# A change to a kernel

A Trainium2 kernel in Tile for eight cores. Each change is traced through the code before it is run; then its result is given, and at the end why.

## The inputs

From the reference program:

~~~python
kernel_name = 'mk_rec_standalone_d1_rec_r8_a6d737'
~~~

The reference program's inputs, by name, type and shape, before any split over the cores:

~~~text
r_x: bfloat16 [1024, 50, 300]
r_label_embedding: bfloat16 [1024, 200, 300]
L0_rec_w1: bfloat16 [300, 8]
L0_rec_b1: bfloat16 [8]
L0_rec_w2: bfloat16 [8, 1]
L0_rec_w3: bfloat16 [300, 8]
L0_rec_b3: bfloat16 [8]
L0_rec_w4: bfloat16 [8, 1]
L0_rec_w5: bfloat16 [600, 300]
L0_rec_b5: bfloat16 [300]
L0_rec_w6: bfloat16 [300, 300]
L0_rec_b6: bfloat16 [300]
L0_rec_w7: bfloat16 [44850, 300]
L0_rec_b7: bfloat16 [300]
L0_rec_w8: bfloat16 [600, 300]
L0_rec_b8: bfloat16 [300]
L0_rec_v: bfloat16 [300, 4]
~~~

## The kernel

This version passes the check below.

~~~python
import numpy as np
import ml_dtypes
import concourse.bass as bass
from concourse import mybir
from concourse.masks import make_identity
dt = mybir.dt
BF = dt.bfloat16
F32 = dt.float32
OP = mybir.AluOpType
AF = mybir.ActivationFunctionType
AX = mybir.AxisListType
S8 = ("core_a", "core_b", "hbm")
GROUPS = [list(range(8))]
E = 300
T, R = 6, 8
PAD = -4294967295.0
SPLIT = [(4, 6), (3, 10)] + [(3, 12)] * 3 + [(4, 9), (5, 6), (6, 6)]
PIECES = ((0, 3), (3, 6), (6, 8))
QC = ((0, 1), (2, 3))
def input_shard_spec():
    return {"r_x": (S8, None, None), "r_label_embedding": (S8, None, None)}
def _tables():
    blocks = []
    for jb in range(38):
        lo, hi = 1 + R * jb, min(R * jb + R, 299)
        j0 = min(lo, 292)
        for ib in range(50):
            i0 = T * ib
            if i0 >= hi:
                continue
            blocks.append((i0, j0, lo, hi))
    assert len(blocks) <= 1024
    idx = np.zeros((8, 128, 4 + T), np.int32)
    msk = np.zeros((8, 128, T, R), np.float32)
    for n in range(1024):
        c, p = n % 8, n // 8
        i0, j0, lo, hi = blocks[n] if n < len(blocks) else (0, 1, 1, 0)
        idx[c, p, 0], idx[c, p, 1], idx[c, p, 8], idx[c, p, 9] = i0, j0, E + i0, E + j0
        for a in range(T):
            i = i0 + a
            idx[c, p, 2 + a] = i * (599 - i) // 2 + j0 - i - 1
            for t in range(R):
                j = j0 + t
                if lo <= j <= hi and i < j:
                    msk[c, p, a, t] = 1.0
    assert idx.min() >= 0 and idx[:, :, 2:8].max() + R <= 44850
    return idx, msk
def kernel(tc, ins, outs):
    nc = tc.nc
    x, lab, w7 = ins["r_x"], ins["r_label_embedding"], ins["L0_rec_w7"]
    W = {k: ins["L0_rec_" + k] for k in ("w1", "b1", "w2", "w3", "b3", "w4", "w5", "b5", "w6", "b6", "b7", "w8", "b8", "v")}
    idx_np, msk_np = _tables()
    idx_d = nc.inline_tensor(idx_np, name="pair_idx")
    msk_d = nc.inline_tensor(msk_np, name="pair_msk")
    cst = np.zeros((128, 128 + 128), np.float32)
    for p in range(128):
        cst[p, (p % 16) * 8:(p % 16) * 8 + 8] = 1.0
        cst[p, 128 + (p % 8) * 16 + p // 8] = 1.0
    cst_d = nc.inline_tensor(cst.astype(ml_dtypes.bfloat16), name="sel_cst")
    bm_np = np.zeros((100, 6), np.float32)
    bm_np[:50, 0] = 1.0
    bm_np[50:, 1] = 1.0
    for k in range(2):
        for h in range(2):
            bm_np[16 * (k + 1) * h:16 * (k + 1) * (h + 1), 2 + 2 * k + h] = 1.0
    bm_d = nc.inline_tensor(bm_np, name="half_msk")
    hdr = [nc.dram_tensor(f"h_all{q}", [len(QC[q]), E, 256], BF) for q in range(2)]
    with (
        tc.sbuf_pool(name="const", bufs=1) as cp,
        tc.sbuf_pool(name="work", bufs=2) as wk,
        tc.psum_pool(name="ps", bufs=1) as pp,
    ):
        mine = [cp.tile([16, hi - lo, 200], BF, name=f"mine{lo}") for lo, hi in PIECES]
        every = [nc.dram_tensor(f"res_all{lo}", [8, hi - lo, 16, 200], BF) for lo, hi in PIECES]
        frs = [cp.tile([128, E], BF, name=f"fr{s}") for s in range(8)]
        with (
            tc.collective(
                replica_groups=GROUPS,
                shared_outs=[h[:, :, :] for h in hdr] + [f[:] for f in frs] + [e[:, :, :, :] for e in every],
                sems=11 + len(PIECES),
            ) as cc,
        ):
            _body(tc, nc, cc, cp, wk, pp, x, lab, w7, W, idx_d, msk_d, cst_d, bm_d, hdr, mine, every, frs, outs)
def _body(tc, nc, cc, cp, wk, pp, x, lab, w7, W, idx_d, msk_d, cst_d, bm_d, hdr, mine, every, frs, outs):
    V, A, G, P, SP = nc.vector, nc.scalar, nc.gpsimd, nc.tensor, nc.sync
    big = lambda nm: wk.tile([128, 25, E], BF, name=nm, tag="big", bufs=4)
    def psum(shape, dtype, nm, tag="mm", bufs=3):
        return pp.tile(shape, dtype, name=nm, tag=tag, bufs=bufs)
    xq = []
    def load_x(q, parts):
        xt = big(f"xt{q}")[0:100, 0:16, :]
        for lo, hi in parts:
            d = SP.dma_start(out=xt[:, lo:hi, :], in_=x[32 * q + 2 * lo:32 * q + 2 * hi].rearrange("(g t) n e -> (t n) g e", t=2))
        xq.append(xt)
        return d
    w13 = cp.tile([100, 2, 3, 8], BF, name="w13")
    w24 = cp.tile([128, 2, 8], BF, name="w24")
    b13 = cp.tile([64, 2, 8], BF, name="b13")
    it = cp.tile([128, 4 + T], dt.int32, name="it")
    row = lambda k: W[k].rearrange("t o -> (t o)")[None, :].to_broadcast([128, 8]) if len(W[k].shape) == 2 else W[k][None, :].to_broadcast([128, 8])
    with nc.allow_non_contiguous_dma(reason="small weights"):
        for h, a in enumerate(("w1", "w3")):
            A.dma_start(out=w13[:, h], in_=W[a][:, :].rearrange("(c p) t -> p c t", p=100))
        A.dma_start(out=w24[:, 0], in_=row("w2"))
        load_x(0, ((0, 8), (8, 16)))
        SP.dma_start(out=w24[:, 1], in_=row("w4"))
        load_x(1, ((0, 16),))
        pid = G.partition_id()
        G.dma_start(out=it[:], in_=idx_d[bass.ds(pid, 1), :, :].rearrange("a p n -> (a p) n"))
        for h in range(2):
            for k, a in enumerate((("b1", "w2"), ("b3", "w4"))[h]):
                G.dma_start(out=b13[32 * h:32 * h + 32, k], in_=row(a)[0:32])
    bm = cp.tile([100, 6], F32, name="bm")
    SP.dma_start(out=bm[:], in_=bm_d[:, :])
    w5 = cp.tile([100, 6 * E + 28], BF, name="w5")
    SP.dma_start(out=w5[:, 0:6 * E].rearrange("p (c e) -> p c e", c=6), in_=W["w5"][:, :].rearrange("(c p) e -> p c e", p=100))
    load_x(2, ((0, 16),))
    br = cp.tile([9, 100], BF, name="br")
    for k, b in enumerate(("b5", "b6", "b7")):
        SP.dma_start(out=br[3 * k:3 * k + 3, :], in_=W[b][:].rearrange("(c e) -> c e", c=3))
    load_x(3, ((0, 16),))
    mk = cp.tile([128, T, R], F32, name="mk")
    pid2 = SP.partition_id()
    SP.dma_start(out=mk[:], in_=msk_d[bass.ds(pid2, 1), :, :, :].rearrange("a p n m -> (a p) n m"))
    cs = cp.tile([128, 256], BF, name="cs")
    SP.dma_start(out=cs[:], in_=cst_d[:, :])
    b8 = cp.tile([1, E], BF, name="b8")
    SP.dma_start(out=b8[:], in_=W["b8"][:].rearrange("(o e) -> o e", o=1))
    sel = cs[:, 0:128]
    gat = cs[:, 128:256].rearrange("p (g b) -> p g b", g=8)
    w6 = cp.tile([100, 3, E], BF, name="w6")
    w8 = cp.tile([100, 6, E], BF, name="w8")
    lts = []
    st = {}
    def load_label(s_, gate):
        lt = big(f"lt{s_}")
        for lo, hi in ((0, 13), (13, 25)):
            d = SP.dma_start(out=lt[:, lo:hi, :], in_=lab[16 * s_:16 * (s_ + 1), :, :].rearrange("b (g k) u -> (b g) k u", g=8)[:, lo:hi, :])
            if lo == 0:
                tc.add_manual_dep(d.ins, gate.ins.name, mybir.DependencyInfo(mybir.DependencyClass.Sync, mybir.DependencyReason.DATA), reason="keep the DMA queues short for the exchanges")
        lts.append(lt)
    with tc.manual_schedule():
        warm = cp.tile([128, 256], BF, name="warm")
        V.memset(warm[:], 0.0)
        ones = cp.tile([1, 128], BF, name="ones")
        V.memset(ones[:], 1.0)
        ident = cp.tile([128, 128], BF, name="ident")
        make_identity(nc, ident[:])
        idf = cp.tile([100, 100], F32, name="idf")
        make_identity(nc, idf[:])
        V.memset(w5[:, 6 * E:], 0.0)
        xTs = [cp.tile([100, 828], BF, name=f"xT{k}") for k in range(6)]
        for xT in xTs:
            V.memset(xT[:, 800:], 0.0)
        tl = cp.tile([1, 8], F32, name="tl")
        A.activation(tl[:], ones[0:1, 0:8], AF.Exp)
        scb = psum([128, 64, 2, 2], F32, "scb", "res", 1)
        scs = scb[:]
        pw_ = psum([128, 256], F32, "pwarm", "acc", 2)
        def busy(n):
            for _ in range(n):
                P.matmul(pw_[:], lhsT=warm[:, 0:128], rhs=warm[:, 0:256], start=True, stop=True)
        busy(18)
        def mask_ops(q):
            Q = q // 2
            nf = len(QC[Q])
            xu = xq[q].bitcast(dt.uint16)
            if q == QC[Q][0]:
                st["am", Q] = wk.tile([100, 32], F32, name="am")
                st.setdefault(("zz", Q), None)
                if st["zz", Q] is None:
                    st["zz", Q] = wk.tile([100, 2, 64], F32, name="zz")
            am, zz = st["am", Q], st["zz", Q]
            mm = wk.tile([100, 16, 284], dt.uint16, name="mm", tag="prod")
            flat = mm[:].rearrange("p g n -> p (g n)")
            m1, m2, m3, m4 = [flat[:, 16 * o:16 * (o + n)].rearrange("p (g n) -> p g n", g=16) for o, n in ((0, 150), (150, 76), (226, 38), (264, 20))]
            m1h = [lambda e, g=g: e.tensor_tensor(out=m1[:, g], in0=xu[:, g, 0:150], in1=xu[:, g, 150:300], op=OP.bitwise_or) for g in (slice(0, 8), slice(8, 16))]
            if q != 2:
                m1h[1](G)
            if q == 3:
                m1h[0](G)
            yield
            if q < 3:
                m1h[0](V)
            if q == 2:
                yield
            if q == 2:
                m1h[1](V)
                yield
            V.tensor_tensor(out=m2, in0=m1[:, :, 0:76], in1=m1[:, :, 74:150], op=OP.bitwise_or)
            yield
            V.tensor_tensor(out=m3, in0=m2[:, :, 0:38], in1=m2[:, :, 38:76], op=OP.bitwise_or)
            yield
            V.tensor_tensor(out=m4, in0=m3[:, :, 0:20], in1=m3[:, :, 18:38], op=OP.bitwise_or)
            yield
            V.tensor_scalar(m4, m4, 0x7FFF, None, op0=OP.bitwise_and)
            yield
            o = 16 * (q - QC[Q][0])
            V.tensor_reduce(out=am[:, o:o + 16], in_=m4, axis=AX.X, op=OP.max)
            yield
            if q == QC[Q][-1]:
                n = 16 * nf
                V.tensor_scalar(zz[:, 1, 0:2 * n].rearrange("p (h g) -> p h g", h=2), am[:, None, 0:n].to_broadcast([100, 2, n]), 0.0, PAD, op0=OP.is_equal, op1=OP.mult)
            yield
        def step(gen, n=1):
            for _ in range(n):
                next(gen, None)
        pbds = [cp.tile([100, 4, 144 * len(QC[q])], BF, name=f"pbd{q}") for q in range(2)]
        ms = [mask_ops(q) for q in range(4)]
        for q in range(2):
            V.memset(pbds[q][:], 0.0)
        step(ms[0], 1)
        step(ms[1], 1)
        vi = cp.tile([128, T * 4], BF, name="vi")
        vj = cp.tile([128, R * 4], BF, name="vj")
        off = lambda k: bass.IndirectOffsetOnAxis(ap=it[:, k:k + 1], axis=0)
        G.indirect_dma_start(out=vi[:], out_offset=None, in_=W["v"][:, :], in_offset=off(0))
        G.indirect_dma_start(out=vj[:], out_offset=None, in_=W["v"][:, :], in_offset=off(1))
        wt = [cp.tile([128, R, E], BF, name=f"wt{a}") for a in range(T)]
        def load_w7(a):
            st["w7", a] = G.indirect_dma_start(out=wt[a][:].rearrange("p r e -> p (r e)"), out_offset=None, in_=w7[:, :], in_offset=off(2 + a))
        for a in range(4):
            load_w7(a)
        gp = cp.tile([128, T, R, 4], F32, name="gp")
        sela = cp.tile([128, 128, 8], BF, name="sela")
        gg = cp.tile([128, T, R], F32, name="gg")
        def pair_tables():
            vj4 = vj[:].rearrange("p (r c) -> p r c", c=4)
            for a in range(T):
                G.tensor_tensor(out=gp[:, a], in0=vj4, in1=vi[:, None, a * 4:(a + 1) * 4].to_broadcast([128, R, 4]), op=OP.mult)
        def make_sela():
            st["sela"] = G.tensor_copy(sela[:], ident[:, :, None].to_broadcast([128, 128, 8]))
        def pair_g():
            V.tensor_reduce(out=gg[:], in_=gp[:], axis=AX.X, op=OP.add)
            V.tensor_tensor(out=gg[:], in0=gg[:], in1=mk[:], op=OP.mult)
        todo = {0: [], 1: [], 2: []}
        for a_ in range(T):
            for t_ in range(R):
                todo[1 if t_ in (3, 4, 6) or (t_ in (1, 5) and a_ > 2) else 0].append((a_, t_))
        def scale(eng, n):
            for _ in range(min(n, len(todo[eng]))):
                a, t = todo[eng].pop(0)
                o, sc = wt[a][:, t, :], gg[:, a, t:t + 1]
                if eng == 2:
                    G.tensor_scalar(o, o, sc, None, op0=OP.mult)
                elif eng == 1:
                    A.activation(o, o, AF.Copy, scale=sc)
                else:
                    V.tensor_scalar(o, o, sc, None, op0=OP.mult)
        wab = cp.tile([100, 3, 2, 2], BF, name="wab")
        bz = cp.tile([64, 1], F32, name="bz")
        bT = cp.tile([100, 9], F32, name="bT")
        def score_weights():
            wp = cp.tile([100, 3, 2, 8], F32, name="wp")
            ws = cp.tile([100, 3, 2], F32, name="ws")
            V.tensor_tensor(out=wp[:], in0=w13[:].rearrange("p h c t -> p c h t"), in1=w24[0:100, None].to_broadcast([100, 3, 2, 8]), op=OP.mult)
            V.tensor_reduce(out=ws[:], in_=wp[:], axis=AX.X, op=OP.add)
            V.tensor_copy(wab[:, :, :, 0], ws[:])
            V.tensor_tensor(out=wab[:, :, :, 1], in0=ws[:], in1=wab[:, :, :, 0], op=OP.subtract)
        def score_bias():
            bp = cp.tile([64, 8], F32, name="bp")
            V.tensor_tensor_reduce(out=bp[:], in0=b13[:, 0], in1=b13[:, 1], scale=1.0, scalar=0.0, op0=OP.mult, op1=OP.add, accum_out=bz[:])
        def bias_T():
            pbt = psum([100, 9], BF, "pbt")
            P.transpose(pbt[:], br[:], ident[0:9, 0:9])
            V.tensor_copy(bT[:], pbt[:])
        def tr(u, cs_=range(3)):
            q, hf = u // 2, u % 2
            for c in cs_:
                pt = psum([100, 8, 100], BF, "pt", *(("acc", 2) if c == 1 else ("tp", 2)))
                if c == 2:
                    busy(2)
                for g in range(8):
                    P.transpose(pt[:, g, :], xq[q][:, 8 * hf + g, c * 100:(c + 1) * 100], ident[0:100, 0:100])
                xT = xTs[3 * hf + c][:, 0:800].rearrange("p (g m) -> p g m", g=8)
                if c == 1 and u not in (2, 3):
                    V.tensor_copy(xT, pt[:])
                else:
                    A.copy(xT, pt[:])
        def score(u):
            for g in range(8):
                for c in range(3):
                    P.matmul(scs[:, 8 * u + g], lhsT=xTs[3 * (u % 2) + c][:, g * 100:g * 100 + 128], rhs=wab[:, c].rearrange("p h l -> p (h l)"), start=(c == 0), stop=(c == 2), skip_group_check=True)
        def zsum(Q):
            n = 16 * len(QC[Q])
            if ("zz", Q) not in st:
                st["zz", Q] = wk.tile([100, 2, 64], F32, name="zz")
            V.tensor_reduce(out=st["zz", Q][:, 0, 0:2 * n].rearrange("p (h g) -> p g h", h=2), in_=scs[0:100, 16 * QC[Q][0]:16 * QC[Q][0] + n], axis=AX.X, op=OP.add)
        def z0(Q):
            nf = len(QC[Q])
            n = 32 * nf
            zz = st["zz", Q]
            zt = psum([64, 2, 100], F32, "zt")
            for k in range(2):
                P.transpose(zt[0:n, k, :], zz[:, k, 0:n], idf[:])
            s = wk.tile([64, 100], F32, name="s")
            A.activation(s[0:n], zt[0:n, 0, :], AF.Exp, bias=bz[0:n])
            st["s", Q] = s, zt
        def z1(Q):
            n = 32 * len(QC[Q])
            s, zt = st["s", Q]
            s2 = wk.tile([64, 2, 50], F32, name="s2")
            nm = wk.tile([64, 2], F32, name="nm")
            for t in range(2):
                V.tensor_tensor_reduce(out=s2[0:n, t], in0=zt[0:n, 1, 50 * t:50 * t + 50], in1=s[0:n, 50 * t:50 * t + 50], scale=-1.0, scalar=3.0e38, op0=OP.add, op1=OP.min, accum_out=nm[0:n, t:t + 1])
            pe = wk.tile([64, 2, 50], F32, name="pe")
            sm = wk.tile([64, 2], F32, name="sm")
            for t in range(2):
                A.activation(pe[0:n, t, :], s2[0:n, t], AF.Exp, scale=-1.0, bias=nm[0:n, t:t + 1], accum_out=sm[0:n, t:t + 1])
            st["pe", Q] = pe, sm
        def z2(Q):
            n = 32 * len(QC[Q])
            pe, sm = st["pe", Q]
            rs = wk.tile([64, 2], F32, name="rs")
            V.reciprocal(rs[0:n], sm[0:n])
            pb = wk.tile([64, 2, 50], BF, name="pb")
            V.tensor_tensor(out=pb[0:n], in0=pe[0:n], in1=rs[0:n, :, None].to_broadcast([n, 2, 50]), op=OP.mult)
            st["pb", Q] = pb
        def z3(Q):
            nf = len(QC[Q])
            n = 32 * nf
            pb = st["pb", Q]
            ptr = psum([100, 64], BF, "ptr")
            P.transpose(ptr[:, 0:n], pb[0:n].rearrange("p t n -> p (t n)"), ident[0:n, 0:n])
            pv = pbds[Q][:].rearrange("p j (i x) -> p j i x", x=36)
            for t in range(2):
                V.tensor_scalar(pv[:, :, :, 2 * t:2 * t + 2], ptr[:, 0:n].rearrange("p (h j i) -> p j i h", h=2, j=4), bm[:, t:t + 1], None, op0=OP.mult)
        def pool_q(Q):
            ni = 4 * len(QC[Q])
            pq = psum([128, E], F32, "pq")
            for i in range(ni):
                for j in range(4):
                    g = ni * j + i
                    P.matmul(pq[32 * j:32 * j + 32, :], lhsT=pbds[Q][:, j, 32 * i:32 * i + 32], rhs=xq[QC[Q][g // 16]][:, g % 16, :], start=(i == 0), stop=(i == ni - 1), tile_position=(0, 32 * j), skip_group_check=True)
            qs = wk.tile([128, E], BF, name="qs")
            A.copy(qs[:], pq[:])
            st["qs", Q] = qs
        def q_tr(Q):
            nf = len(QC[Q])
            qs = st["qs", Q]
            pt = psum([100, 3, 128], BF, "qt")
            for c in range(3):
                P.transpose(pt[:, c, :], qs[:, c * 100:(c + 1) * 100], ident[:])
            qT = wk.tile([100, 2, 3, 64], BF, name="qT")
            pv = pt[:].rearrange("p c (j y h) -> p h c j y", j=4, h=2)
            for h in range(2):
                V.tensor_copy(qT[:, h, :, 0:32 * nf].rearrange("p c (j y) -> p c j y", j=4), pv[:, h, :, :, 0:8 * nf])
            st["qT", Q] = qT
        hTs = [cp.tile([100, 3, 64], BF, name=f"hT{h}") for h in range(2)]
        def dense_h(Q, mid=lambda: None):
            dense_mm(Q)
            dense_out(Q, mid)
        def dense_mm(Q):
            n = 32 * len(QC[Q])
            qT = st["qT", Q]
            ph = st["ph", Q] = psum([128, 3, 64], F32, "ph")
            for c in range(3):
                for k in range(6):
                    P.matmul(ph[:, c, 0:n], lhsT=w5[:, k * E + c * 100:k * E + c * 100 + 128], rhs=qT[:, k // 3, k % 3, 0:n], start=(k == 0), stop=(k == 5))
        def dense_out(Q, mid=lambda: None):
            nf = len(QC[Q])
            n = 32 * nf
            ph = st["ph", Q]
            hq = cp.tile([100, nf, 3, 32], BF, name=f"hq{Q}")
            V.tensor_tensor(out=hq[:].rearrange("p f c b -> p c f b"), in0=ph[0:100, :, 0:n].rearrange("p c (f b) -> p c f b", f=nf), in1=bT[:, 0:3, None, None].to_broadcast([100, 3, nf, 32]), op=OP.add)
            inc = cc.remote_dma_broadcast_einops(hdr[Q][:, :, :].rearrange("f (c p) (r b) -> f c p r b", c=3, r=8), hq[:], remote_sem=cc.sems[Q], repeat="R p f c b -> S f c p R b")
            mid()
            cc.wait_inc(cc.sems[Q], inc, acquire=[hdr[Q][:, :, :]])
            A.copy(hTs[Q][:, :, 0:n].rearrange("p c (f b) -> p f c b", f=nf), hq[:])
        hab = {}
        def expand(k):
            src = hdr[k // 2][:, :, :].rearrange("f e n -> (f e) n")
            ha = cp.tile([128, T, 256], BF, name=f"ha{k}")
            hb = cp.tile([128, R, 256], BF, name=f"hb{k}")
            o = (8, 9) if k % 2 else (0, 1)
            st["ha", k] = G.indirect_dma_start(out=ha[:].rearrange("p t b -> p (t b)"), out_offset=None, in_=src, in_offset=off(o[0]))
            G.indirect_dma_start(out=hb[:].rearrange("p t b -> p (t b)"), out_offset=None, in_=src, in_offset=off(o[1]))
            hab[k] = ha, hb
        xas = {}
        def make_xa(s_, a):
            q, hf = s_ // 2, s_ % 2
            ha, hb = hab[q]
            xa = wk.tile([128, R, 128], BF, name="xa", bufs=8)
            bv = hb[:].rearrange("p t (r f b) -> p t r f b", r=8, f=2)[:, :, :, hf, :]
            av = ha[:].rearrange("p t (r f b) -> p t r f b", r=8, f=2)[:, :, :, hf, :]
            V.tensor_tensor(out=xa[:].rearrange("p t (r b) -> p t r b", r=8), in0=bv, in1=av[:, a:a + 1].to_broadcast([128, R, 8, 16]), op=OP.mult)
            xas[s_, a] = xa
        tr(0)
        score_weights()
        tr(1)
        step(ms[0], 2)
        score(0)
        tr(2)
        step(ms[0], 5)
        score(1)
        tr(3)
        score_bias()
        step(ms[1], 2)
        score(2)
        tr(4, (0, 1))
        step(ms[1], 5)
        score(3)
        zsum(0)
        tr(4, (2,))
        busy(7)
        step(ms[2], 1)
        z0(0)
        z1(0)
        step(ms[2], 1)
        tr(5, (0,))
        z2(0)
        score(4)
        busy(7)
        z3(0)
        bias_T()
        step(ms[2], 1)
        tr(5, (1,))
        pool_q(0)
        step(ms[2], 2)
        tr(5, (2,))
        q_tr(0)
        busy(2)
        score(5)
        pair_tables()
        step(ms[3], 1)
        dense_mm(0)
        step(ms[2], 3)
        dense_out(0)
        expand(0)
        for a in range(4, T):
            load_w7(a)
        expand(1)
        tr(6, (0, 1))
        pair_g()
        tr(6, (2,))
        scale(0, 5)
        tr(7, (0,))
        scale(1, 1)
        score(6)
        scale(0, 5)
        busy(2)
        tr(7, (1, 2))
        scale(1, 2)
        scale(0, 5)
        busy(2)
        score(7)
        step(ms[3], 2)
        scale(1, 6)
        busy(12)
        make_xa(0, 0)
        def cross_mm(s_, a):
            if a == 0:
                st["pf", s_] = psum([128, E], F32, "pf", "acc", 2)
            for t in range(R):
                P.matmul(st["pf", s_][:], lhsT=xas[s_, a][:, t, :], rhs=wt[a][:, t, :], start=(a == 0 and t == 0), stop=(a == T - 1 and t == R - 1))
        def send_f(s_):
            fs = wk.tile([128, E], BF, name="fs")
            A.copy(fs[:], st["pf", s_][:])
            sem = cc.sems[3 + s_]
            inc = cc.remote_dma_broadcast_einops(frs[s_][:], fs[:], remote_sem=sem, rearrange="R (S b) e -> S (R b) e")
            cc.wait_inc(sem, inc, acquire=[frs[s_][:]])
        base = cp.tile([128, E], BF, name="base")
        V.memset(base[:], 0.0)
        def base_bias():
            bTb = cp.tile([100, 3], BF, name="bTb")
            V.tensor_copy(bTb[:], bT[:, 6:9])
            pbo = psum([1, E], F32, "pbo")
            for c in range(3):
                P.matmul(pbo[:], lhsT=bTb[:, c:c + 1], rhs=w8[:, 3 + c, :], start=(c == 0), stop=(c == 2))
            bo = cp.tile([1, E], BF, name="bo")
            V.tensor_tensor(out=bo[:], in0=pbo[:], in1=b8[:], op=OP.add)
            st["bo"] = bo
        def make_base(h):
            f6 = cp.tile([100, 3, 64], BF, name=f"f6{h}")
            pf6 = psum([100, 3, 64], F32, "pf6")
            for c in range(3):
                for k in range(3):
                    P.matmul(pf6[:, c, :], lhsT=w6[:, k, c * 100:(c + 1) * 100], rhs=hTs[h][:, k, :], start=(k == 0), stop=(k == 2))
            V.tensor_tensor(out=f6[:], in0=pf6[:], in1=bT[:, 3:6, None].to_broadcast([100, 3, 64]), op=OP.add)
            st["f6", h] = f6
        def make_base2(h):
            f6 = st["f6", h]
            pbt_ = psum([128, E], F32, "pbase")
            pb = pbt_[64 * h:64 * h + 64, :]
            kw = dict(tile_position=(0, 64 * h), skip_group_check=True)
            for c in range(3):
                P.matmul(pb, lhsT=f6[:, c, :], rhs=w8[:, c, :], start=(c == 0), stop=False, **kw)
            P.matmul(pb, lhsT=ones[:, 0:64], rhs=st["bo"][:], start=False, stop=True, **kw)
            A.copy(base[64 * h:64 * h + 64], pb)
        def out8_a(s_):
            pT = psum([100, 3, 128], F32, "pT")
            for c in range(3):
                P.matmul(pT[:, c, :], lhsT=frs[s_][:, c * 100:(c + 1) * 100], rhs=sel, start=True, stop=True)
            f7 = wk.tile([100, 3, 128], BF, name="f7")
            st["f7i", s_] = A.copy(f7[:], pT[:])
            st["f7", s_] = f7
        def out8_b(s_):
            f7 = st["f7", s_]
            po = psum([128, E], F32, "po")
            P.matmul(po[:], lhsT=sela[:, 16 * s_:16 * s_ + 16, :].rearrange("p b g -> p (b g)"), rhs=base[:], start=True, stop=False)
            for c in range(3):
                P.matmul(po[:], lhsT=f7[:, c, :], rhs=w8[:, 3 + c, :], start=False, stop=(c == 2))
            ob = wk.tile([128, E], BF, name="ob")
            A.copy(ob[:], po[:])
            st["ob", s_] = ob
            st["rr", s_] = wk.tile([128, 25], F32, name="rr", bufs=4)
            st["prod", s_] = wk.tile([128, 16, E], BF, name="prod", tag="prod")
        def lab_pool(s_, lo, hi):
            lt, ob, prod = lts[s_], st["ob", s_], st["prod", s_]
            NA, NP = SPLIT[s_]
            ks = list(range(NA, NA + NP, 2))
            if hi < 9:
                ks = ks[:len(ks) // 2]
            elif lo:
                ks = ks[len(ks) // 2:]
            for k in ks:
                n = min(2, NA + NP - k)
                st["lp", s_, lo] = G.tensor_tensor(out=prod[:, k:k + n, :], in0=lt[:, k:k + n, :], in1=ob[:, None, :].to_broadcast([128, n, E]), op=OP.mult)
        def lab_mul(s_):
            lt, ob, prod = lts[s_], st["ob", s_], st["prod", s_]
            NA = SPLIT[s_][0]
            V.tensor_tensor(out=prod[:, 0:NA, :], in0=lt[:, 0:NA, :], in1=ob[:, None, :].to_broadcast([128, NA, E]), op=OP.mult)
        def lab_ttr(s_, lo, hi):
            lt, ob, rr = lts[s_], st["ob", s_], st["rr", s_]
            for k in range(max(25 - hi, sum(SPLIT[s_])), 25 - lo):
                junk = wk.tile([128, E], BF, name="junk")
                V.tensor_tensor_reduce(out=junk[:], in0=lt[:, k, :], in1=ob[:], scale=1.0, scalar=0.0, op0=OP.mult, op1=OP.add, accum_out=rr[:, k:k + 1])
        def lab_acc(s_, lo, hi):
            prod, rr = st["prod", s_], st["rr", s_]
            for k in range(lo, min(hi, sum(SPLIT[s_]))):
                junk2 = wk.tile([128, E], BF, name="junk2")
                A.activation(junk2[:], prod[:, k, :], AF.Copy, accum_out=rr[:, k:k + 1])
        def fin_a(s_):
            rb = wk.tile([128, 25], BF, name="rb")
            V.tensor_copy(rb[:], st["rr", s_][:])
            st["rb", s_] = rb
        def fin_b(s_):
            rb = st["rb", s_]
            pres = psum([16, 200], F32, "pres", "res", 1)
            st["pres", s_] = pres
            for g in range(8):
                P.matmul(pres[:, g * 25:(g + 1) * 25], lhsT=gat[:, g, :], rhs=rb[:], start=True, stop=True)
        def fin_c(s_):
            pres = st["pres", s_]
            for i, (lo, hi) in enumerate(PIECES):
                if lo <= s_ < hi:
                    A.copy(mine[i][:, s_ - lo, :], pres[:])
                if s_ == hi - 1:
                    sem = cc.sems[11 + i]
                    inc = cc.remote_dma_broadcast_einops(every[i][:, :, :, :], mine[i][:], remote_sem=sem, repeat="R p s f -> S R s p f")
                    cc.wait_inc(sem, inc, acquire=[every[i][:, :, :, :]])
                    SP.dma_start(out=outs[0][:, :].rearrange("(r s p) k -> r s (p k)", p=16, s=8)[:, lo:hi, :], in_=every[i][:, :, :, :].rearrange("r s p k -> r s (p k)"))
        make_xa(0, 1)
        hooks = {}
        for w_, k in ((w6, "w6"), (w8, "w8")):
            d = SP.dma_start(out=w_[:], in_=W[k][:, :].rearrange("(c p) e -> p c e", p=100))
            tc.add_manual_dep(d.ins, st["ha", 0].ins.name, mybir.DependencyInfo(mybir.DependencyClass.Sync, mybir.DependencyReason.DATA), reason="behind the first exchange")
        def hook(s_, a):
            def add(fn):
                hooks[s_, a] = fn
            return add
        @hook(0, 0)
        def _():
            scale(0, 3)
            scale(1, 5)
            make_xa(0, 2)
            make_xa(0, 3)
        @hook(0, 1)
        def _():
            scale(0, 3)
            scale(1, 5)
            make_xa(0, 4)
        @hook(0, 2)
        def _():
            scale(0, 3)
            scale(1, 5)
            make_xa(0, 5)
            load_label(0, st["ha", 1])
        @hook(0, 3)
        def _():
            step(ms[3], 6)
            zsum(1)
        @hook(0, 4)
        def _():
            z0(1)
        @hook(0, 5)
        def _():
            z1(1)
            z2(1)
            base_bias()
        @hook(1, 0)
        def _():
            z3(1)
            make_base(0)
        @hook(1, 1)
        def _():
            pool_q(1)
            make_base2(0)
        @hook(1, 2)
        def _():
            q_tr(1)
        @hook(1, 3)
        def _():
            dense_h(1)
            expand(2)
        @hook(3, 0)
        def _():
            make_base(1)
        @hook(3, 1)
        def _():
            make_base2(1)
        for s_ in range(8):
            nx = s_ + 1 < 8
            for a in range(T):
                cross_mm(s_, a)
                hooks.get((s_, a), lambda: None)()
                if a == 0:
                    if s_ >= 3:
                        fin_a(s_ - 3)
                    if s_ >= 2:
                        lab_ttr(s_ - 2, 6, 25)
                        lab_acc(s_ - 2, 4, 9)
                if a == 1 and s_ >= 3:
                    fin_b(s_ - 3)
                if nx and s_ == 0:
                    if a == 4:
                        make_xa(1, 0)
                    if a == 5:
                        for k in range(1, 4):
                            make_xa(1, k)
                elif s_ == 1 and a == 0:
                    make_xa(1, 4)
                    make_xa(1, 5)
                if nx and a < 4 and s_ > 0:
                    for k in ((0, 1), (2,), (3,), (4,))[a]:
                        make_xa(s_ + 1, k)
                if a == 2 and s_ >= 1:
                    out8_a(s_ - 1)
                    if s_ >= 2:
                        load_label(s_, st["f7i", s_ - 1])
                    if s_ >= 3:
                        fin_c(s_ - 3)
                    if s_ >= 2:
                        lab_acc(s_ - 2, 9, 11)
                if a == 3 and s_ >= 1:
                    out8_b(s_ - 1)
                    if s_ >= 2:
                        lab_acc(s_ - 2, 11, 16)
                    lab_mul(s_ - 1)
                    lab_pool(s_ - 1, 0, 3)
                    lab_ttr(s_ - 1, 0, 1)
                if a == 4 and nx and s_ > 0:
                    make_xa(s_ + 1, 5)
                if a == 4 and s_ >= 1:
                    lab_ttr(s_ - 1, 1, 6 if nx else 10)
                    lab_acc(s_ - 1, 0, 4 if nx else 2)
            send_f(s_)
            if s_ == 0:
                make_sela()
                load_label(1, st["sela"])
            else:
                if s_ == 2:
                    expand(3)
                lab_pool(s_ - 1, 3, 9)
        fin_a(5)
        lab_ttr(6, 10, 25)
        lab_acc(6, 2, 6)
        out8_a(7)
        fin_b(5)
        fin_c(5)
        lab_acc(6, 6, 7)
        out8_b(7)
        lab_acc(6, 7, 25)
        lab_mul(7)
        lab_pool(7, 0, 9)
        lab_ttr(7, 0, 3)
        fin_a(6)
        lab_acc(7, 0, 3)
        fin_b(6)
        fin_c(6)
        lab_ttr(7, 3, 25)
        lab_acc(7, 3, 25)
        fin_a(7)
        fin_b(7)
        fin_c(7)
~~~

## The check

Each version is built for the chip and then run in the instruction-level simulator with its race detector on. The run must end, and the outputs must be finite and agree with the reference within bounds. A version can fail by a data race, a semaphore race, a deadlock, NaN or inf, wrong values, a read of memory that it has not written, or a refusal by the build. The simulator fills memory that was never written with NaN and refuses most reads of bytes that still belong to an earlier tile. Tile gives a tile its slot at its first write; tiles of one tag take their slots in the order in which the code first writes them, while other ready work may be reordered; a deadlock over slots is found when the kernel is built.

## Change 1, to the kernel above

~~~diff
--- before.py
+++ after.py
@@ -14,7 +14,7 @@
 E = 300
 T, R = 6, 8
 PAD = -4294967295.0
-SPLIT = [(4, 6), (3, 10)] + [(3, 12)] * 3 + [(4, 9), (5, 6), (6, 6)]
+SPLIT = [(6, 4), (3, 10)] + [(3, 12)] * 3 + [(4, 9), (5, 6), (6, 6)]
 PIECES = ((0, 3), (3, 6), (6, 8))
 QC = ((0, 1), (2, 3))
 def input_shard_spec():
@@ -149,6 +149,9 @@
         idf = cp.tile([100, 100], F32, name="idf")
         make_identity(nc, idf[:])
         V.memset(w5[:, 6 * E:], 0.0)
+        base = cp.tile([128, E], BF, name="base")
+        V.memset(base[:], 0.0)
+        bTb = cp.tile([100, 3], BF, name="bTb")
         xTs = [cp.tile([100, 828], BF, name=f"xT{k}") for k in range(6)]
         for xT in xTs:
             V.memset(xT[:, 800:], 0.0)
@@ -236,7 +239,7 @@
         todo = {0: [], 1: [], 2: []}
         for a_ in range(T):
             for t_ in range(R):
-                todo[1 if t_ in (3, 4, 6) or (t_ in (1, 5) and a_ > 2) else 0].append((a_, t_))
+                todo[2 if (a_, t_) in ((4, 5), (5, 1), (5, 5)) else 1 if t_ in (3, 4, 6) or (a_, t_) == (4, 1) else 0].append((a_, t_))
         def scale(eng, n):
             for _ in range(min(n, len(todo[eng]))):
                 a, t = todo[eng].pop(0)
@@ -264,6 +267,7 @@
             pbt = psum([100, 9], BF, "pbt")
             P.transpose(pbt[:], br[:], ident[0:9, 0:9])
             V.tensor_copy(bT[:], pbt[:])
+            V.tensor_copy(bTb[:], pbt[:, 6:9])
         def tr(u, cs_=range(3)):
             q, hf = u // 2, u % 2
             for c in cs_:
@@ -394,38 +398,39 @@
         step(ms[0], 5)
         score(1)
         tr(3)
-        score_bias()
         step(ms[1], 2)
         score(2)
-        tr(4, (0, 1))
+        tr(4, (0,))
         step(ms[1], 5)
         score(3)
         zsum(0)
         tr(4, (2,))
-        busy(7)
+        busy(6)
         step(ms[2], 1)
+        score_bias()
         z0(0)
         z1(0)
-        step(ms[2], 1)
+        tr(4, (1,))
         tr(5, (0,))
         z2(0)
-        score(4)
-        busy(7)
+        step(ms[2], 1)
+        busy(6)
         z3(0)
         bias_T()
         step(ms[2], 1)
         tr(5, (1,))
         pool_q(0)
         step(ms[2], 2)
+        score(4)
+        q_tr(0)
+        step(ms[2], 2)
         tr(5, (2,))
-        q_tr(0)
-        busy(2)
-        score(5)
         pair_tables()
         step(ms[3], 1)
         dense_mm(0)
-        step(ms[2], 3)
         dense_out(0)
+        step(ms[2], 2)
+        score(5)
         expand(0)
         for a in range(4, T):
             load_w7(a)
@@ -444,9 +449,10 @@
         scale(0, 5)
         busy(2)
         score(7)
-        step(ms[3], 2)
         scale(1, 6)
+        scale(2, 3)
         busy(12)
+        scale(0, 5)
         make_xa(0, 0)
         def cross_mm(s_, a):
             if a == 0:
@@ -459,11 +465,7 @@
             sem = cc.sems[3 + s_]
             inc = cc.remote_dma_broadcast_einops(frs[s_][:], fs[:], remote_sem=sem, rearrange="R (S b) e -> S (R b) e")
             cc.wait_inc(sem, inc, acquire=[frs[s_][:]])
-        base = cp.tile([128, E], BF, name="base")
-        V.memset(base[:], 0.0)
         def base_bias():
-            bTb = cp.tile([100, 3], BF, name="bTb")
-            V.tensor_copy(bTb[:], bT[:, 6:9])
             pbo = psum([1, E], F32, "pbo")
             for c in range(3):
                 P.matmul(pbo[:], lhsT=bTb[:, c:c + 1], rhs=w8[:, 3 + c, :], start=(c == 0), stop=(c == 2))
@@ -561,45 +563,46 @@
             return add
         @hook(0, 0)
         def _():
-            scale(0, 3)
-            scale(1, 5)
+            scale(1, 3)
             make_xa(0, 2)
             make_xa(0, 3)
         @hook(0, 1)
         def _():
             scale(0, 3)
-            scale(1, 5)
+            scale(1, 4)
             make_xa(0, 4)
         @hook(0, 2)
         def _():
             scale(0, 3)
-            scale(1, 5)
+            scale(1, 3)
             make_xa(0, 5)
             load_label(0, st["ha", 1])
         @hook(0, 3)
         def _():
-            step(ms[3], 6)
+            step(ms[3], 8)
             zsum(1)
         @hook(0, 4)
         def _():
+            base_bias()
+        @hook(0, 5)
+        def _():
             z0(1)
-        @hook(0, 5)
+        @hook(1, 0)
         def _():
             z1(1)
             z2(1)
-            base_bias()
-        @hook(1, 0)
-        def _():
-            z3(1)
             make_base(0)
         @hook(1, 1)
         def _():
-            pool_q(1)
+            z3(1)
             make_base2(0)
         @hook(1, 2)
         def _():
+            pool_q(1)
+        @hook(1, 3)
+        def _():
             q_tr(1)
-        @hook(1, 3)
+        @hook(1, 4)
         def _():
             dense_h(1)
             expand(2)
@@ -620,7 +623,7 @@
                     if s_ >= 2:
                         lab_ttr(s_ - 2, 6, 25)
                         lab_acc(s_ - 2, 4, 9)
-                if a == 1 and s_ >= 3:
+                if a == 3 and s_ >= 3:
                     fin_b(s_ - 3)
                 if nx and s_ == 0:
                     if a == 4:
@@ -638,8 +641,6 @@
                     out8_a(s_ - 1)
                     if s_ >= 2:
                         load_label(s_, st["f7i", s_ - 1])
-                    if s_ >= 3:
-                        fin_c(s_ - 3)
                     if s_ >= 2:
                         lab_acc(s_ - 2, 9, 11)
                 if a == 3 and s_ >= 1:
@@ -649,6 +650,8 @@
                     lab_mul(s_ - 1)
                     lab_pool(s_ - 1, 0, 3)
                     lab_ttr(s_ - 1, 0, 1)
+                if a == 4 and s_ >= 3:
+                    fin_c(s_ - 3)
                 if a == 4 and nx and s_ > 0:
                     make_xa(s_ + 1, 5)
                 if a == 4 and s_ >= 1:
~~~

### Trace

1. Hunks in order.
- `SPLIT[0]` goes from (4, 6) to (6, 4): `prod` and `rr` of s_=0.
- `base` with its memset, and `bTb`, are hoisted; both stay in `cp`.
- `todo`: new partition of the 48 (a, t) scalings, engine 2 now used.
- `bias_T` also writes `bTb` from `pbt`.
- Opening schedule: `score_bias`, `tr(4,(1,))`, `score(4)`, `score(5)` and the `ms[2]` steps move; `busy` counts change.
- `step(ms[3], 2)` goes; `scale(2, 3)` and `scale(0, 5)` appear.
- `base_bias` loses the `bTb` lines.
- Hooks (0,0) to (1,4) are re-dealt: PSUM tag `mm`, `scb`, `cc.sems[1]`.
- `fin_b` moves to a==3 and `fin_c` to a==4: PSUM tag `res`, `mine`, sems 11 and up.

2. SPLIT[0]. Does every column of `rr` get one writer, and every read row of `prod` a writer? `lab_mul(0)` writes rows 0:6. `ks = range(6, 10, 2)` is [6, 8]; `lab_pool(0,0,3)` takes [6] (rows 6, 7) and `lab_pool(0,3,9)` takes [8] (rows 8, 9). `lab_acc` runs k 0..3 at s_=1, then 4..8, then 9, capped by the sum 10. `lab_ttr(0,0,1)` does k=24, (1,6) does 19..23, (6,25) does 10..18. All 25 columns are written, and rows 0..9 precede their reads.

3. `todo`. Engine 2 gets (4,5), (5,1), (5,5). Engine 1 gets t=3,4,6 for six a, plus (4,1): 19. Engine 0 gets five t for each a=0..3 (20), then t=0,2,7 for a=4 and a=5 (6): 26. The total is 48.
Calls on engine 0: 5+5+5, the new 5, then 3 in hook (0,1) and 3 in (0,2): 26. Engine 1: 1+2+6, then 3+4+3: 19. Engine 2: 3. Nothing is left unscaled.

4. Is each piece scaled before `cross_mm(0, a)`, which the loop emits before the hook of the same a? Before the loop engine 0 has done 20, all of a=0..3, and engine 1 has done 9, all of a=0..2. Hook (0,0) does a=3 on engine 1, before `cross_mm(0, 3)`. Hook (0,1) does engine 0's a=4 and engine 1's (4,1), (4,3), (4,4), (4,6). Hook (0,2) does a=5 on both. `cross_mm(0, 4)` comes after hook (0,3). Every product is scaled in time.

5. Is the pool scaling legal and ordered? `G.tensor_scalar(o, o, sc, None, op0=OP.mult)` touches only `wt` and `gg`, both SBUF, so the PSUM ban does not apply. Per partition it reads and writes its own 16-partition share, so the Trainium skill's GPSIMD page's warning about cores reading what a different core wrote is not met. `load_w7(4)` and `load_w7(5)` stand before it, and `pair_g` writes `gg` before; Tile draws those waits. On the G queue it follows `expand(0)` and `expand(1)` and precedes `make_sela`; nothing it needs is behind it on G.

6. `base`, `bTb`. The memset precedes both `make_base2` copies. `V.tensor_copy(bTb[:], pbt[:, 6:9])` reads PSUM at element 6, byte 12, in bf16; the PSUM page lets VectorE read any dtype at element alignment, and one PSUM input is used. The values match those formerly routed through fp32 `bT`. `base_bias` reads `bTb` long afterwards.

7. Mask generators. ms[2] yields: 1 allocate, 2 and 3 the m1 halves, 4 m2, 5 m3, 6 m4, 7 and, 8 reduce, 9 nothing. New steps: 1+1+1+2+2+2 = 9, so the reduce runs. ms[3]: 1 early, then 8 in hook (0,3); m2 through the `zz` write are its steps 2 to 7, all there. `zsum(1)` and `z0(1)` follow.
Tag `prod`, two slots: mm2's first write comes at its step 2, after ms[0] is spent; mm3's at `step(ms[3], 1)`, after ms[1] is spent. `prod` of s_=0 follows mm2's reduce, and that of s_=1 follows hook (0,3). No slot waits on later work.

8. `xTs` reuse. Even u share 0..2, odd u share 3..5. `tr(4,(0,))` follows `score(2)`; `tr(4,(2,))` and `tr(4,(1,))` both precede the moved `score(4)`, and `tr(6)` follows that. `tr(5)` pieces follow `score(3)`, end before `score(5)`, and `tr(7,(0,))` comes after `score(5)`. No stale transposes are read.

9. Can `tr(4,(1,))` after `z1(0)` cycle? Its `acc` slot was held by tr(3)'s c=1 tile, copied out by A earlier; `pw_` keeps the other until `busy(12)`. V runs `z1`'s reduces, which need A's Exp, which needs P's transposes and `bz`. `score_bias()` now stands directly before `z0(0)`, so `bz` is written first. All of these are earlier in code order.

10. Tag `mm`, three slots. Opening: zt, ptr, pbt, pq, qt, ph, unchanged in order. Loop: pbo (0,4) slot a; zt (0,5) b; pf6 (1,0) c; ptr (1,1) a, pbo freed by the `bo` add; pbase b, zt freed by `z1(1)` in hook (1,0); pq (1,2) c, pf6 freed by `f6`; pT a, after z3's reads of ptr; qt (1,3) b; po c; ph (1,4) a. Each freeing reader is emitted before its successor's first write. That closes the deadlock question.

11. Producers for the later hooks. `z3(1)` writes `pbds[1]` at (1,1), `pool_q(1)` reads it at (1,2), `q_tr(1)` uses `qs` at (1,3), `dense_h(1)` uses `qT` at (1,4). `make_base(1)` reads `hTs[1]` at (3,0). `expand(2)` at (1,4) precedes `make_xa(4, 0)` at s_=3. lt2 takes xt2's slot at s_=2, after `pool_q(1)`. `make_base2(0)` needs `st["bo"]`, set at (0,4) after the w8 load was issued. w8 waits on `st["ha", 0]`, which the first cross product needs anyway.

12. Semaphores. `dense_h(1)` still comes between `send_f(0)` and `send_f(1)` with its own `cc.sems[1]`; the increment and wait pairs are unchanged. How `wait_inc` places its waits is not printed.

13. Tag `res`, one slot. `scb`'s last read is `zsum(1)` at (0,3). `fin_b(0)` writes `pres` at s_=3, a=3; `fin_c(0)` copies it at a=4; `fin_b(1)` comes at s_=4, a=3. At s_=7 `fin_c(4)` precedes the tail's `fin_b(5)`. `rb` from `fin_a` at a=0 has two buffers and is read at a=3. Pieces still go out at s_=2, 5, 7, once each.

14. Weighing: no fault was found. The riskiest new access is the pool engine's in-place scaling of `wt[4]` and `wt[5]`, closed by `scale(2, 3)` standing before the loop and after `load_w7` and `pair_g`. The re-dealt `mm` order comes next and closes on the slot walk in step 10. The forecast is that the version passes.

Verdict before the run: it passes the check (chance of passing: 90 in 100).

### Result

The version passed the check.

## Why change 1 passed

A near version read memory that it had not written, or went out of bounds:

~~~text
concourse.bass_interp.WorkerFailure: Worker process crashed during simulation: 1 (exit code 1), 2 (exit code 1), 3 (exit code 1), 4 (exit code 1), 5 (exit code 1), 6 (exit code 1), 7 (exit code 1), 8 (exit code 1)
Worker 1 raised RuntimeError: Attempt to read data for sbuf tensor bz_250 (id: 62) accessed memory that's uninitialized
(The other workers' errors are in this exception's `raised`, and on stderr.)
~~~

From that version to this one:

~~~diff
--- before.py
+++ after.py
@@ -150,4 +150,7 @@
         make_identity(nc, idf[:])
         V.memset(w5[:, 6 * E:], 0.0)
+        base = cp.tile([128, E], BF, name="base")
+        V.memset(base[:], 0.0)
+        bTb = cp.tile([100, 3], BF, name="bTb")
         xTs = [cp.tile([100, 828], BF, name=f"xT{k}") for k in range(6)]
         for xT in xTs:
@@ -265,4 +268,5 @@
             P.transpose(pbt[:], br[:], ident[0:9, 0:9])
             V.tensor_copy(bT[:], pbt[:])
+            V.tensor_copy(bTb[:], pbt[:, 6:9])
         def tr(u, cs_=range(3)):
             q, hf = u // 2, u % 2
@@ -404,11 +408,11 @@
         busy(6)
         step(ms[2], 1)
+        score_bias()
         z0(0)
-        score_bias()
         z1(0)
         tr(4, (1,))
         tr(5, (0,))
         z2(0)
-        score(4)
+        step(ms[2], 1)
         busy(6)
         z3(0)
@@ -417,14 +421,14 @@
         tr(5, (1,))
         pool_q(0)
-        step(ms[2], 1)
+        step(ms[2], 2)
+        score(4)
+        q_tr(0)
+        step(ms[2], 2)
         tr(5, (2,))
-        busy(2)
-        q_tr(0)
-        busy(4)
         pair_tables()
         step(ms[3], 1)
         dense_mm(0)
         dense_out(0)
-        step(ms[2], 4)
+        step(ms[2], 2)
         score(5)
         expand(0)
@@ -462,9 +466,5 @@
             inc = cc.remote_dma_broadcast_einops(frs[s_][:], fs[:], remote_sem=sem, rearrange="R (S b) e -> S (R b) e")
             cc.wait_inc(sem, inc, acquire=[frs[s_][:]])
-        base = cp.tile([128, E], BF, name="base")
-        V.memset(base[:], 0.0)
         def base_bias():
-            bTb = cp.tile([100, 3], BF, name="bTb")
-            V.tensor_copy(bTb[:], bT[:, 6:9])
             pbo = psum([1, E], F32, "pbo")
             for c in range(3):
@@ -584,22 +584,24 @@
         @hook(0, 4)
         def _():
+            base_bias()
+        @hook(0, 5)
+        def _():
             z0(1)
-        @hook(0, 5)
-        def _():
-            base_bias()
+        @hook(1, 0)
+        def _():
             z1(1)
             z2(1)
-        @hook(1, 0)
-        def _():
-            z3(1)
             make_base(0)
         @hook(1, 1)
         def _():
-            pool_q(1)
+            z3(1)
             make_base2(0)
         @hook(1, 2)
         def _():
+            pool_q(1)
+        @hook(1, 3)
+        def _():
             q_tr(1)
-        @hook(1, 3)
+        @hook(1, 4)
         def _():
             dense_h(1)
~~~

`z0` runs `A.activation(s[0:n], zt[0:n, 0, :], AF.Exp, bias=bz[0:n])`. The only writer of `bz` is `score_bias`, through `accum_out=bz[:]`. Change 1 takes `score_bias()` from between `tr(3)` and `step(ms[1], 2)` and puts it directly before `z0(0)`, so the write now comes in the call just before the one that holds the first read.

The near version has `z0(0)` and then `score_bias()`. Its message names the SBUF tensor `bz_250` as read while uninitialized, which fits Q=0's read of all 64 rows (n = 32·2). The dependency follows traced order: a writer that comes later in the code cannot be what an earlier read waits for. This rule comes from the code order and the message. With the two lines swapped, Tile sees the VectorE write first and makes ScalarE wait for it. `z0(1)` reads the same `bz` later.

The message names the tensor, not the instruction; `z0(0)` is the only printed read of `bz` ahead of the late write. The near version's other differences have no run of their own (not run).

On a chip. No chip run of this version is shown, and a pass in the simulator leaves that open.

The trace in hindsight. The forecast was right. Step 9 decided it: "`score_bias()` now stands directly before `z0(0)`, so `bz` is written first." That is the line whose swap breaks the near version, although step 14 ranked the Pool scaling as riskier. Recounts agree: 26 + 19 + 3 = 48 scalings, nine steps of ms[2], one plus eight of ms[3], and the three-slot walk of tag `mm`.

Step 12 left the placing of `wait_inc` open: by default it executes nothing, and later accesses to the `acquire=` buffers wait for the count. Thus the `wait_inc` that moves with `dense_h(1)` to (1, 4) holds no engine by itself. The pass settles the doubts over slots in steps 7, 10 and 13, since a deadlock over slots is found when the kernel is built.

To carry over. When a change moves a small producer such as `score_bias()` next to its consumer, find the first read of what it writes and check that the write stands earlier in the traced code, because a later write orders nothing for that read.
